# A change to a kernel

A Trainium2 kernel in raw Bass. Each change is traced through the code before it is run; then its result is given, and at the end why.

## The inputs

The reference program's inputs, by name, type and shape:

~~~text
x: float32 [2, 1024, 256]
cond_1024: float32 [2, 256]
L0_cond_router_w: float32 [8, 256]
L0_cond_router_t_w: float32 [8, 256]
L0_cond_router_bias: float32 [8]
L0_cond_sw1: float32 [512, 256]
L0_cond_sw3: float32 [512, 256]
L0_cond_sw2: float32 [256, 512]
L0_cond_rw1: float32 [8, 128, 256]
L0_cond_rw2: float32 [8, 256, 128]
L0_attn_inproj_f: float32 [256, 1024]
L0_attn_conv_w_f: float32 [512, 4]
L0_attn_conv_b_f: float32 [512]
L0_attn_xproj_f: float32 [512, 48]
L0_attn_dt_w_f: float32 [16, 512]
L0_attn_dt_b_f: float32 [512]
L0_attn_Alog_f: float32 [512, 16]
L0_attn_Dp_f: float32 [512]
L0_attn_outproj_f: float32 [512, 256]
L0_attn_inproj_b: float32 [256, 1024]
L0_attn_conv_w_b: float32 [512, 4]
L0_attn_conv_b_b: float32 [512]
L0_attn_xproj_b: float32 [512, 48]
L0_attn_dt_w_b: float32 [16, 512]
L0_attn_dt_b_b: float32 [512]
L0_attn_Alog_b: float32 [512, 16]
L0_attn_Dp_b: float32 [512]
L0_attn_outproj_b: float32 [512, 256]
L0_attn_gate_w: float32 [512, 256]
L0_attn_gate_b: float32 [256]
L0_attn_proj_w: float32 [256, 256]
L0_attn_proj_b: float32 [256]
L0_ffn_phi: float32 [256, 64, 32]
L0_ffn_W: float32 [64, 256, 256]
L0_ffn_b: float32 [64, 256]
~~~

## The kernel

This version passes the check below. Parts that the changes do not touch are left out, as marked.

~~~python
import itertools
from contextlib import ExitStack
import numpy as np
import concourse.bass as bass
from concourse import mybir
F32 = mybir.dt.float32
F32R = mybir.dt.float32r
ALU = mybir.AluOpType
ACT = mybir.ActivationFunctionType
AX_X = mybir.AxisListType.X
P = 128
BATCH, SEQ, DM = 2, 1024, 256
TOKENS = BATCH * SEQ
CT = 512
KC = DM // P
# ... lines 16 to 21 stand in the diff
    return mm
def wait(eng, semaphore, value):
    if isinstance(value, int) and value <= 0:
        return
    eng.wait_ge(semaphore, value)
def moe_phase(nc, a, cond, ahead):
    with ExitStack() as ctx:
        def sb(name, shape, dtype=F32):
            return ctx.enter_context(nc.sbuf_tensor("moe_" + name, shape, dtype))
        def ps(name, shape):
            return ctx.enter_context(nc.psum_tensor("moe_" + name, shape, F32))
        def sem(name):
            return ctx.enter_context(nc.semaphore("moe_" + name))
        NT = TOKENS // P
        CB, NC = SEQ // CT, TOKENS // CT
        TPB = SEQ // P
        HB = 4
        xT = sb("xT", [P, KC, TOKENS])
        sw1, sw3 = sb("sw1", [P, KC, SHARED]), sb("sw3", [P, KC, SHARED])
        sw2 = sb("sw2", [P, SU, DM])
        rw1, rw2 = sb("rw1", [P, KC, EXPERTS * P]), sb("rw2", [P, EXPERTS, DM])
        x_s = [sb(f"x_s{i}", [P, KC, TOKENS], F32R) for i in range(2)]
        w1_s = [sb(f"w1_s{i}", [P, KC, UNITS * P], F32R) for i in range(2)]
# ... lines 45 to 51 stand in the diff
                  (sw2[:], w2_s, (slice(0, SU), slice(None)))]
        SPLITS += [(rw1[:, k, :], w1_s, (k, slice(SHARED, UNITS * P))) for k in range(KC)]
        SPLITS += [(rw2[:, e:e + SU, :], w2_s, (slice(SU + e, 2 * SU + e), slice(None))) for e in range(0, EXPERTS, SU)]
        SPLITS += [(xT[:, :, c * CT:(c + 1) * CT], x_s, (slice(None), slice(c * CT, (c + 1) * CT))) for c in range(1, NC)]
        X0, SW1, SW3, SW2, RW1, RW2, X1 = 1, 2, 3, 4, 6, 8, 9
# ... lines 57 to 95 stand in the diff
                  for flat in (sw3[:].rearrange("p k c -> p (k c)"), sw2[:].rearrange("p u c -> p (u c)"),
                               rw2_flat[:, 0:KC * CT], rw2_flat[:, KC * CT:2 * KC * CT])]
        raw_in, fold_done = sem("raw_in"), sem("fold_done")
        block = ctx.enter_context(nc.Block())
        @block.sync
        def _(sp):
            def load_raw(d):
                wait(sp, fold_done, len(pieces) * d)
                sp.dma_start(raw[:], a["inwu"][d]).then_inc(raw_in, 16)
                sp.dma_start(rw1[:].rearrange("p k c -> p (k c)"), a["convw"][d].partition_broadcast(P)).then_inc(raw_in, 16)
            def store_folded(d):
                sp.wait_ge(fold_done, len(pieces) * (d + 1))
# ... lines 108 to 127 stand in the diff
                if c == 2:
                    for cc in range(KC):
                        sp.wait_ge(stored[0][cc], 2 * 16)
                    ahead.load_tokens(sp, cond, 0)
                for cc in range(KC):
                    sp.wait_ge(second_read, KC * c + cc + 1)
                    sp.dma_start(cond[2 * b, :, cc, h * CT:(h + 1) * CT], out_sb[:, cc, :]
                                 ).then_inc(stored[0][cc], 16)
                    sp.wait_ge(turned_back, KC * c + cc + 1)
                    sp.dma_start(cond[2 * b + 1, :, cc, (CB - 1 - h) * CT:(CB - h) * CT], rev_sb[:, cc, :]
                                 ).then_inc(stored[1][cc], 16)
                if c < 2:
                    store_folded(c)
                if c == 0:
                    load_raw(1)
            for slot in stored[0] + stored[1]:
                sp.wait_ge(slot, 16 * NC)
# ... lines 145 to 194 stand in the diff
                            wait(pe, second_read, KC * c)
                        mm = split_products(nc, second[:, cc, :], [w[:, u, cc * P:(cc + 1) * P] for w in w2_s],
                                            [h[:, u % HB, :] for h in hid_s], u == 0, u == UNITS - 1)
                        if u == UNITS - 1:
                            mm.then_inc(second_done, 1)
# ... lines 200 to 212 stand in the diff
            def high(s):
                if s == 0:
                    act.wait_ge(loaded_x[0], 16)
                elif s < X1 - 1:
                    act.wait_ge(loaded_w[(0, 1, 2, 3, 3, 4, 4)[s - 1]], 16)
# ... lines 218 to 229 stand in the diff
                    act.wait_ge(hid_used, (UNITS - 1) * c + u - HB + 1)
                else:
                    wait(act, second_done, KC * c)
                nc.scalar.activation(hid_s[0][:, u % HB, :], hid[:, u % 2, :], ACT.Copy).then_inc(hid_high, 1)
            def chunk(c, first_chunk=False):
                for u in range(UNITS):
                    act.wait_ge(first_done, 2 * (UNITS * c + u) + 1)
# ... lines 237 to 244 stand in the diff
                for cc in range(KC):
                    act.wait_ge(second_done, KC * c + cc + 1)
                    wait(act, stored[0][cc], 16 * c)
                    wait(act, turned_back, KC * (c - 1) + cc + 1)
                    nc.scalar.activation(out_sb[:, cc, :], second[:, cc, :], ACT.Copy,
                                         scale=1.0 / (1 + TOP_K)).then_inc(second_read, 1)
            chunk(0, first_chunk=True)
            with act.Fori(1, NC) as c:
                chunk(c)
# ... lines 254 to 259 stand in the diff
            for d in range(2):
                pool.wait_ge(raw_in, 2 * 16 * (d + 1))
                wait(pool, ahead.folded, len(pieces) * 16 * d)
                for i, piece in enumerate(pieces):
                    half, c = divmod(i, KC)
                    own = slice(half * DC // 2, (half + 1) * DC // 2)
                    columns = raw[:, c, :].rearrange("p (d c) -> p d c", d=DC)[:, own].unsqueeze(2)
                    nc.gpsimd.tensor_tensor(piece, columns.to_broadcast([P, DC // 2, TAPS, P]), taps_wide[:, own], ALU.mult
                                            ).then_inc(fold_done, 1)
        @block.vector
        def _(dve):
            links = [0]
            def link(ins):
# ... lines 273 to 335 stand in the diff
DC = DIN // P
GROUPS = 2 * BATCH
HALVES = SEQ // CT
D32 = 32
NG, NJ, NI = P // D32, NST * D32 // P, P // D32
PERIODS = GROUPS * DC
UPP = NJ * NI
UNITS_ALL = PERIODS * UPP
# ... lines 344 to 359 left out
def pe_chores(k, p, r):
    n = k + 1
    more, done = n < GROUPS, k > 0
    if r == 0:
        step = [("t", k, p + 1)] if p + 1 < DC else [("t", n, 0)] if more else []
# ... lines 365 to 393 left out
class GateLoads:
    def __init__(self, nc, ctx):
        self.weights = ctx.enter_context(nc.sbuf_tensor("gate_weights", [P, 2 * KC, DM], F32))
        self.bias = ctx.enter_context(nc.sbuf_tensor("gate_bias", [P, KC], F32))
        self.loaded = ctx.enter_context(nc.semaphore("gate_loaded"))
    def load(self, sp, a):
        for dst, name in ((self.weights, "gatew"), (self.bias, "gateb")):
            sp.dma_start(dst[:], a[name]).then_inc(self.loaded, 16)
class FirstLoads:
    def __init__(self, nc, ctx, fold):
        def sb(name, shape):
            return ctx.enter_context(nc.sbuf_tensor("scan_" + name, shape, F32))
# ... lines 406 to 418 left out
    def load_vectors(self, sp, a):
        for dst, name in ((self.vec, "vecs"), (self.neg_a, "alog"), (self.one_row, "one_row"), (self.xw, "xw"), (self.dtw, "dtw"),
                          (self.taps, "taps")):
            sp.dma_start(dst[:], a[name]).then_inc(self.vecs, 16)
# ... lines 423 to 431 left out
def mamba_phase(nc, a, cond, bc_rows, dd_rows, y_all, ahead):
    with ExitStack() as ctx:
        def sb(name, shape):
            return ctx.enter_context(nc.sbuf_tensor("scan_" + name, shape, F32))
        def ps(name, shape):
            return ctx.enter_context(nc.psum_tensor("scan_" + name, shape, F32))
        def sem(name):
            return ctx.enter_context(nc.semaphore("scan_" + name))
# ... lines 440 to 444 left out
        ident, sel = sb("ident", [P, P]), sb("sel", [P, D32])
# ... lines 446 to 487 left out
        def step_add(engine, eng, w):
            eng.wait_ge(soft, (HALVES + 2) * (w + 1))
            freed(eng, *(("t", *divmod(w, DC), h) for h in range(HALVES)))
            engine.tensor_tensor(dd[:, 0, :], dd[:, 0, :], dd[:, 1, :], ALU.add).then_inc(delta_done, 1)
        def step_du(engine, eng, w):
# ... lines 493 to 495 left out
            engine.tensor_tensor(dd[:, 1, :], dd[:, 0, :], uc[:, k % 2, dc, :], ALU.mult).then_inc(du_done, 1)
# ... lines 497 to 501 left out
        def _(sp):
# ... lines 503 to 505 left out
            def load_rows(k, j):
# ... lines 507 to 511 left out
                for i in range(2):
                    src = bc_rows[k][i * NST + NG * j:i * NST + NG * (j + 1), :]
                    sp.dma_start(bc[:, j, i, :], src.unsqueeze(0).to_broadcast([D32, NG, SEQ])).then_inc(bc_in[j], 16)
# ... lines 515 to 518 left out
            def load_rep(w, i):
# ... lines 520 to 526 left out
                src = dd_rows[w % 2][i * D32:(i + 1) * D32].rearrange("d k t -> d (k t)")
                sp.dma_start(rep[:, e % REPS].rearrange("p k t -> p (k t)"),
                             src.unsqueeze(1).to_broadcast([D32, NG, 2 * SEQ])).then_inc(rep_in[e % REPS], 16)
# ... lines 530 to 540 left out
            for dst, name in ((ident, "ident"), (sel, "sel")):
                sp.dma_start(dst[:], a[name]).then_inc(consts_in, 16)
# ... lines 543 to 591 left out
        def _(pe):
# ... lines 593 to 612 left out
            def first_in_proj(dc, h):
                out, done = claim(("u", 0, dc, h))
# ... lines 615 to 617 left out
                mm.then_inc(done, 1)
# ... lines 619 to 627 left out
            def x_proj(k, h):
                out, done = claim(("x", k, h))
# ... lines 630 to 633 left out
                mm.then_inc(done, 1)
            def step_size(k, dc, h):
                out, done = claim(("t", k, dc, h))
                freed(pe, *(("x", k, i) for i in range(HALVES)))
                nc.tensor.matmul(out, dtw[:, k % 2, dc * P:(dc + 1) * P], dbl[0:DTR + 1, h * CT:(h + 1) * CT],
                                 start=True, stop=True).then_inc(done, 1)
            def z_gate(k, dc, h):
                out, done = claim(("z", k, dc, h))
# ... lines 642 to 646 left out
                mm.then_inc(done, 1)
            def out_proj(k, cc, h):
                out, done = claim(("o", k, cc, h))
# ... lines 650 to 654 left out
                mm.then_inc(done, 1)
# ... lines 656 to 697 left out
        def _(act):
# ... lines 699 to 707 left out
            def first_conv(dc, h):
                x, free = ready(act, "u", 0, dc, h)
                nc.scalar.activation(u0[:, dc, TAPS - 1 + h * CT:TAPS - 1 + (h + 1) * CT], x, ACT.Copy).then_inc(u0_done, 1)
                nc.scalar.activation(uc[:, 0, dc, h * CT:(h + 1) * CT], x, ACT.Identity, scale=taps[:, dc, TAPS - 1:TAPS],
                                     bias=vec[:, 0, 0, dc:dc + 1]).then_inc(free, 1)
# ... lines 713 to 902 left out
NEXP, SLOTS = 64, 32
NP = NEXP * SLOTS
NCH = NP // CT
MT = SEQ // P
# ... lines 907 to 909 left out
def mix_phase(nc, a, y_all, x1_rows, x1_stored, kept, gates):
    xt_s, xm_s = kept["xt_s"], kept["xm_s"]
    with ExitStack() as ctx:
        def sb(name, shape):
            return ctx.enter_context(nc.sbuf_tensor("mix_" + name, shape, F32))
        def ps(name, shape):
            return ctx.enter_context(nc.psum_tensor("mix_" + name, shape, F32))
        def sem(name):
            return ctx.enter_context(nc.semaphore("mix_" + name))
        NC, CB = TOKENS // CT, SEQ // CT
        gw, gb, loaded_w = gates.weights, gates.bias, gates.loaded
# ... lines 921 to 931 left out
        whole = sb("whole", [P, 2, CT])
# ... lines 933 to 937 left out
        loaded_x = [sem(f"loaded_x{b}") for b in range(BATCH)]
# ... lines 939 to 941 left out
        turned, turn_high, low_done = (sem(n) for n in ("turned", "turn_high", "low_done"))
# ... lines 943 to 993 left out
        def _(pe):
# ... lines 995 to 1004 left out
            def project(c):
                pe.wait_ge(y_done, KC * (c + 1))
                for cc in range(KC):
                    if c >= 1:
                        pe.wait_ge(res_done, KC * (c - 1) + cc + 1)
                    for k in range(KC):
                        mm = nc.tensor.matmul(pp[:, cc, :], pw[:, k, cc * P:(cc + 1) * P], y[:, c % 2, k, :],
                                              start=(k == 0), stop=(k == KC - 1))
                    mm.then_inc(proj_mm, 1)
            def turn(g):
# ... lines 1015 to 1021 left out
                for q in range(4):
                    cc, m = q % 2, 2 * j + q // 2
                    src = x1[:, cc, b * SEQ:(b + 1) * SEQ] if kind == 0 else xm_t[:, cc, b, :]
                    mm = nc.tensor.transpose(tr[:, g % 2, q * P:(q + 1) * P], src[:, m * P:(m + 1) * P], kept["ident"][:])
# ... lines 1026 to 1041 left out
        def _(act):
# ... lines 1043 to 1060 left out
            def turned_out(g):
# ... lines 1062 to 1067 left out
                else:
                    high = nc.scalar.activation(xm_s[0][:, b, 2 * j:2 * j + 2, :],
# ... lines 1070 to 1129 left out
        def _(dve):
            links = [2]
            def link(ins):
                links[0] += 1
                ins.then_inc(chain, 1)
                dve.wait_ge(chain, links[0])
# ... lines 1136 to 1146 left out
            def threshold(b, ccs):
                def each(step):
                    for cc in ccs:
                        step(cc, stat[:, KC * b + cc, :]).then_inc(chain, 1)
# ... lines 1151 to 1192 left out
            for j in range(TG):
# ... lines 1194 to 1198 left out
                nc.vector.tensor_tensor(xm_s[1][tile], tr[:, g % 2, :].rearrange("p (m d) -> p m d", m=2),
                                        xm_s[0][tile].bitcast(F32), ALU.subtract).then_inc(turn_read[g % 2], 1)
# ... lines 1201 to 1205 left out
def ffn_phase(nc, a, x1_rows, kept, out):
    xt_s, xm_s, half_sum, phi, phi_s, ident = (kept[n] for n in ("xt_s", "xm_s", "half_sum", "phi", "phi_s", "ident"))
    loaded_phi, phi_split = kept["loaded_phi"], kept["phi_split"]
    with ExitStack() as ctx:
        def sb(name, shape, dtype=F32):
            return ctx.enter_context(nc.sbuf_tensor("ffn_" + name, shape, dtype))
        def ps(name, shape):
            return ctx.enter_context(nc.psum_tensor("ffn_" + name, shape, F32))
        def sem(name):
            return ctx.enter_context(nc.semaphore("ffn_" + name))
# ... lines 1216 to 1229 left out
        part = sb("part", [P, NCH, MT, BATCH])
        den, rden = sb("den", [P, MT, BATCH]), sb("rden", [P, MT, BATCH])
# ... lines 1232 to 1239 left out
        tanh_done, split_done, exp_done = sem("tanh_done"), sem("split_done"), sem("exp_done")
# ... lines 1241 to 1251 left out
        def _(sp):
# ... lines 1253 to 1256 left out
            def chunk(c, final=False):
                for j in range(JT):
                    sp.wait_ge(y_mm, JT * (c - 1) + j + 1)
                    sp.dma_start(wt[:, j], a["ew"][bass.ds(c * JT + j, 1)].rearrange("o p n k e -> (o p) n k e")
                                 ).then_inc(w_loaded[j], 16)
                sp.wait_ge(y_sb, JT * c)
                sp.dma_start(ebias[:], a["ebias"][:, bass.ds(c * JT, JT), :]).then_inc(loaded_b, 16)
                if not final:
                    sp.wait_ge(phi_split, c + 1)
                    sp.dma_start(phi[:], a["phi"][:, :, bass.ds((c + 1) * CT, CT)]).then_inc(loaded_phi, 16)
# ... lines 1267 to 1284 left out
        def _(pe):
            def logits(c, m):
# ... lines 1287 to 1307 left out
            def gather(c, m, b):
                pe.wait_ge(split_done, 2 * (MT * c + m) + 2)
# ... lines 1310 to 1334 left out
            def experts(c, j, first):
# ... lines 1336 to 1342 left out
                elif j == 1:
                    pe.wait_ge(et_act if first else et_dve, MT * (c + 1))
# ... lines 1345 to 1347 left out
                for b in range(BATCH):
                    for k in range(KC):
                        for n in range(XPT):
                            mm = nc.tensor.matmul(bank[n * SLOTS:(n + 1) * SLOTS, b * DM:(b + 1) * DM],
                                                  slots[:, b, k, j * P + n * SLOTS:j * P + (n + 1) * SLOTS],
                                                  wt[:, j, n, k, :], start=(k == 0), stop=(k == KC - 1),
                                                  tile_position=(0, n * SLOTS))
                mm.then_inc(y_mm, 1)
            def chunk(c, first):
                for m in range(MT):
                    logits(c, m)
                    if not first:
                        combine(c - 1, m)
                    if m >= 1:
                        tile_rest(c, m - 1, first)
                tile_rest(c, MT - 1, first)
                for j in range(JT):
                    experts(c, j, first)
# ... lines 1366 to 1371 left out
        def _(act):
            def turn_out(c, m):
                act.wait_ge(et_turned, 2 * (MT * c + m) + 1)
                wait(act, out_done, MT * (c - 1) + m + 1)
                nc.scalar.activation(et[:, 0, :, m * P:(m + 1) * P], tb[:].rearrange("p (j s) -> p j s", j=JT),
                                     ACT.Copy).then_inc(et_act, 1)
            def chunk(c, final=False):
                for m in range(MT):
                    t = MT * c + m
                    wait(act, diff_done, t - 1)
                    for b in range(BATCH):
                        act.wait_ge(l_done, BATCH * t + b + 1)
                        nc.scalar.activation(lsb[:, m % 2, b, :], lg[:, b, :], ACT.Copy).then_inc(l_copied, 1)
                    act.wait_ge(diff_done, t + 1)
                    nc.scalar.activation(tanh[:], tanh[:], ACT.Tanh, scale=0.5
                                         ).then_inc(tanh_done, 1)
                    if m >= 1:
                        turn_out(c, m - 1)
                    act.wait_ge(nm_ready, t + 1)
                    wait(act, et_turned, 2 * (t - 1))
                    for b in range(BATCH):
                        nc.scalar.activation(ex[:, m % 2, b, :], lsb[:, m % 2, b, :], ACT.Exp,
                                             bias=nmax[:, bass.ds(c + 1, 1), m, b],
                                             accum_out=part[:, bass.ds(c, 1), m, b]).then_inc(exp_done, 1)
                    nc.scalar.activation(alpha[:, bass.ds(c, 1), m, :], drop[:, bass.ds(c, 1), m, :], ACT.Exp
                                         ).then_inc(alpha_done, 1)
                turn_out(c, MT - 1)
                act.wait_ge(slots_step, 2 * MT * (c + 1) - 1)
                wait(act, y_mm, JT * c)
                for cc in range(KC):
                    nc.scalar.activation(slots[:, 0, cc, :], sl[:, 0, cc, :], ACT.Identity, scale=-0.5,
                                         bias=half_sum[:, cc, 0:1]).then_inc(sl_act, 1)
                if not final:
                    act.wait_ge(loaded_phi, 16 * (c + 2))
                    act.wait_ge(l_done, BATCH * MT * (c + 1))
                    nc.scalar.activation(phi_s[0][:], phi[:], ACT.Copy).then_inc(phi_high, 1)
# ... lines 1408 to 1417 left out
        def _(dve):
            links = [0]
            def link(ins):
                links[0] += 1
                ins.then_inc(chain, 1)
                dve.wait_ge(chain, links[0])
# ... lines 1424 to 1429 left out
            def add_output(c, m, last=False):
# ... lines 1431 to 1433 left out
                for b in range(BATCH):
                    step = nc.vector.scalar_tensor_tensor(acc[:, m, b, :], acc[:, m, b, :], alpha[:, bass.ds(c, 1), m, b],
                                                          bank[:, b * DM:(b + 1) * DM], ALU.mult, ALU.add)
                step.then_inc(acc_done, 1)
            def chunk(c, first=False, final=False):
                for m in range(MT):
                    t = MT * c + m
                    dve.wait_ge(l_copied, BATCH * (t + 1))
                    nc.vector.tensor_reduce(lmax[:, m, :], lsb[:, m % 2], AX_X, ALU.max, negate=True).then_inc(small, 1)
# ... lines 1443 to 1447 left out
                    nc.vector.tensor_tensor(drop[:, bass.ds(c, 1), m, :], nmax[:, bass.ds(c + 1, 1), m, :],
                                            nmax[:, bass.ds(c, 1), m, :], ALU.subtract).then_inc(nm_ready, 1)
                    wait(dve, split_done, 2 * t)
# ... lines 1451 to 1456 left out
                    nc.vector.tensor_copy(tanh_s[0][:, m % 2, :], tanh[:]).then_inc(split_done, 1)
                    dve.wait_ge(split_done, 2 * t + 1)
                    nc.vector.tensor_tensor(tanh_s[1][:, m % 2, :], tanh[:], tanh_s[0][:, m % 2, :].bitcast(F32),
                                            ALU.subtract).then_inc(split_done, 1)
# ... lines 1461 to 1489 left out
            for c in range(1, NCH):
                link(nc.vector.tensor_tensor(den[:], den[:], alpha[:, c], ALU.mult))
                link(nc.vector.tensor_tensor(den[:], den[:], part[:, c], ALU.add))
            link(nc.vector.reciprocal(rden[:], den[:]))
            for m in range(MT):
# ... lines 1495 to 1497 left out
                for b in range(BATCH):
                    last = nc.vector.scalar_tensor_tensor(xres[:, m % 2, b, :], acc[:, m, b, :], rden[:, m, b:b + 1],
                                                          xres[:, m % 2, b, :], ALU.mult, ALU.add)
                last.then_inc(res_done, 1)
def ffn_inputs(i):
    g = {k: np.asarray(v) for k, v in i.items()}
    w = g["L0_ffn_W"].reshape(NP // P, XPT, KC, P, DM).transpose(0, 3, 1, 2, 4)
    b = g["L0_ffn_b"].reshape(NP // P, XPT, 1, DM)
    return {
        "phi": rows(g["L0_ffn_phi"].reshape(DM, NP)), "ew": np.ascontiguousarray(w),
        "ebias": np.broadcast_to(b, (NP // P, XPT, SLOTS, DM)).reshape(NP // P, P, DM).transpose(1, 0, 2),
    }
CONST = {
    "ident": np.eye(P, dtype=np.float32),
    "sel": np.repeat(np.eye(D32, dtype=np.float32), P // D32, axis=0),
    "one_row": np.eye(XROWS, dtype=np.float32)[:, DTR:DTR + 1],
    "tri": np.broadcast_to(np.tril(np.ones((EXPERTS, EXPERTS), np.float32), -1)[None], (P, EXPERTS, EXPERTS)),
}
def rows(w, k=P):
    w = np.asarray(w)
# ... lines 1518 to 1526 stand in the diff
        "rw2T": np.ascontiguousarray(g["L0_cond_rw2"].transpose(2, 0, 1)),
    }
def mix_and_ffn(nc, a, y_all, x1_rows, out, gates):
    with ExitStack() as ctx:
        kept = {name: ctx.enter_context(nc.sbuf_tensor(name, shape, F32)) for name, shape in (
            ("ident", [P, P]),
            ("phi", [P, KC, CT]),
            ("half_sum", [P, KC, BATCH]),
        )}
        for name, shape in (("xt_s", [P, KC, BATCH, SEQ]), ("xm_s", [P, BATCH, MT, DM]), ("phi_s", [P, KC, CT])):
            kept[name] = [ctx.enter_context(nc.sbuf_tensor(f"{name}{i}", shape, F32R)) for i in range(2)]
        for name in ("loaded_phi", "phi_split"):
            kept[name] = ctx.enter_context(nc.semaphore(name))
        x1_stored = [ctx.enter_context(nc.semaphore(f"x1_stored{q}")) for q in range(2)]
        mix_phase(nc, a, y_all, x1_rows, x1_stored, kept, gates)
        ffn_phase(nc, a, x1_rows, kept, out)
def build(nc, a, out):
    cond = nc.dram_tensor("cond", [GROUPS, P, KC, SEQ], F32).ap()
    bc_rows = nc.dram_tensor("bc_rows", [GROUPS, 2 * NST, SEQ], F32).ap()
    dd_rows = nc.dram_tensor("dd_rows", [2, P, 2, SEQ], F32).ap()
# ... lines 1547 to 1549 left out
    with ExitStack() as outer:
# ... lines 1551 to 1554 left out
        gates = GateLoads(nc, outer)
# ... lines 1556 to 1567 left out
~~~

## The check

Each version is built for the chip and then run in the instruction-level simulator with its race detector on. The run must end, and the outputs must be finite and agree with the reference within bounds. A version can fail by a data race, a semaphore race, a deadlock, NaN or inf, wrong values, a read of memory that it has not written, or a refusal by the build. The simulator fills memory that was never written with NaN and refuses most reads of bytes that still belong to an earlier tile.

## Change 1, to the kernel above

~~~diff
--- before.py
+++ after.py
@@ -16,6 +16,7 @@
 SHARED, EXPERTS, EXPERT_H, TOP_K = 512, 8, 128, 2
 SU = SHARED // P
 UNITS = SU + EXPERTS
+E32 = 32
 def split_products(nc, out, lhs, rhs, first, last):
     for i, (x, y) in enumerate(((0, 0), (0, 1), (1, 0))):
         mm = nc.tensor.matmul(out, lhs[x], rhs[y], start=first and i == 0, stop=last and i == 2)
@@ -45,7 +46,7 @@
         w3_s = [sb(f"w3_s{i}", [P, KC, SHARED], F32R) for i in range(2)]
         w2_s = [sb(f"w2_s{i}", [P, UNITS, DM], F32R) for i in range(2)]
         hid_s = [sb(f"hid_s{i}", [P, HB, CT], F32R) for i in range(2)]
-        comb_s = [sb(f"comb_s{i}", [P, CT // P, EXPERTS], F32R) for i in range(2)]
+        gates_s = sb("gates_s", [P, 2, CT], F32R)
         ident_s = sb("ident_s", [P, P], F32R)
         SPLITS = [(xT[:, :, 0:CT], x_s, (slice(None), slice(0, CT))),
                   (sw1[:], w1_s, (slice(None), slice(0, SHARED))), (sw3[:], w3_s, (slice(None), slice(None))),
@@ -57,39 +58,42 @@
         def part(s, i):
             _, parts, (rows, cols) = SPLITS[s]
             return parts[i][:, rows, cols]
-        rout = sb("rout", [P, KC, EXPERTS])
-        rout_t = sb("rout_t", [P, KC, EXPERTS])
+        rout = sb("rout", [P, KC, E32])
+        rout_t = sb("rout_t", [P, KC, E32])
         temb = sb("temb", [P, KC, BATCH])
-        temb_wide = sb("temb_wide", [P, KC, BATCH, P])
         bias = sb("bias", [P, EXPERTS])
         ident, tri = sb("ident", [P, P]), sb("tri", [P, EXPERTS, EXPERTS])
-        t_logit = sb("t_logit", [P, BATCH, EXPERTS])
-        prob, score, mask, comb = (sb(n, [P, NT, EXPERTS]) for n in ("prob", "score", "mask", "comb"))
+        t_logit, logit_sb = sb("t_logit", [P, 1]), sb("logit_sb", [P, CT])
+        prob, score, mask = (sb(n, [P, NT, EXPERTS]) for n in ("prob", "score", "mask"))
+        comb_wide = sb("comb_wide", [P, NT, E32])
+        comb = comb_wide[:, :, 0:EXPERTS]
         gt, eq = (sb(n, [P, NT, EXPERTS, EXPERTS]) for n in ("gt", "eq"))
         rank = sb("rank", [P, NT, EXPERTS])
         den, rden, big, half = (sb(n, [P, NT]) for n in ("den", "rden", "big", "half"))
         act_h = sb("act_h", [P, 2, CT])
         hid = sb("hid", [P, 2, CT])
-        out_sb, rev_sb = sb("out_sb", [P, KC, CT]), sb("rev_sb", [P, KC, CT])
+        out_sb, rev_sb = (t[:].rearrange("p t a b -> p (t a b)").rearrange("p (k t) -> p k t", k=KC) for t in (gt, eq))
         scratch = sb("scratch", [P, 8])
         first = ps("first", [P, 3, 2, CT])
         second = ps("second", [P, KC, CT])
-        loaded_router = sem("loaded_router")
+        loaded_router, loaded_ident = sem("loaded_router"), sem("loaded_ident")
         loaded_x = [sem(f"loaded_x{c}") for c in range(NC)]
         loaded_w = [sem(f"loaded_w{n}") for n in ("sw1", "sw3", "sw2", "rw1", "rw2")]
-        high_done, split_done = sem("high_done"), sem("split_done")
+        high_done, split_done, sw1_split = sem("high_done"), sem("split_done"), sem("sw1_split")
         ident_done, hid_high, hid_split = sem("ident_done"), sem("hid_high"), sem("hid_split")
         loaded_tri = sem("loaded_tri")
-        wide_made, logits_done, probs_done = sem("wide_made"), sem("logits_done"), sem("probs_done")
+        logits_done, logits_out, logits_turned, probs_done = (sem(n) for n in (
+            "logits_done", "logits_out", "logits_turned", "probs_done"))
         chain = sem("chain")
-        t_done, summed, comb_ready = sem("t_done"), sem("summed"), sem("comb_ready")
+        t_done, t_copied, padded, comb_ready = sem("t_done"), sem("t_copied"), sem("padded"), sem("comb_ready")
+        gates_turned, gates_ready = sem("gates_turned"), sem("gates_ready")
         first_done, act_done = sem("first_done"), sem("act_done")
         hid_done, hid_used = sem("hid_done"), sem("hid_used")
         second_done, second_read = sem("second_done"), sem("second_read")
         turned_back = sem("turned_back")
         stored = [[sem(f"stored{d}_{cc}") for cc in range(KC)] for d in range(2)]
-        logits = first[:, 2, 1, 0:NT * EXPERTS].rearrange("p (t e) -> p t e", e=EXPERTS)
-        t_part = first[:, 1, 1, 0:BATCH * EXPERTS].rearrange("p (b e) -> p b e", e=EXPERTS)
+        by_expert, by_token = second[:, 0, :], second[:, 1, :]
+        t_part, turned = first[:, 2, 1, 0:1], first[:, 1, 1, :]
         raw, taps_wide = sw1, rw1[:].rearrange("p k (d t c) -> p (k d) t c", d=DC // KC, t=TAPS)
         rw2_flat = rw2[:].rearrange("p e c -> p (e c)")
         pieces = [flat.rearrange("p (d t c) -> p d t c", d=DC // KC, t=TAPS)
@@ -108,20 +112,30 @@
                 for i, piece in enumerate(pieces):
                     half, c = divmod(i, KC)
                     sp.dma_start(ahead.fold[d][:, half * DC // 2:(half + 1) * DC // 2, c], piece).then_inc(ahead.folded, 16)
+            def load_x(c):
+                sp.dma_start(xT[:, :, c * CT:(c + 1) * CT], a["xT"][:, :, c * CT:(c + 1) * CT]).then_inc(loaded_x[c], 16)
+            weights = ((sw1, a["sw1T"]), (sw3, a["sw3T"]), (sw2, a["sw2T"]), (rw1, a["rw1T"]), (rw2, a["rw2T"]))
+            def load_w(i):
+                dst, src = weights[i]
+                sp.dma_start(dst[:], src).then_inc(loaded_w[i], 16)
             for dst, src in ((temb, a["temb_T"]), (rout_t, a["router_t_T"]), (rout, a["router_T"])):
                 sp.dma_start(dst[:], src).then_inc(loaded_router, 16)
-            for c in range(NC):
-                sp.dma_start(xT[:, :, c * CT:(c + 1) * CT], a["xT"][:, :, c * CT:(c + 1) * CT]).then_inc(loaded_x[c], 16)
+            load_x(0)
+            load_w(0)
+            for c in range(1, NC):
+                load_x(c)
+            sp.dma_start(ident[:], a["ident"]).then_inc(loaded_ident, 16)
+            load_w(1)
+            load_w(2)
             sp.dma_start(bias[:], a["router_bias"].partition_broadcast(P)).then_inc(loaded_tri, 16)
-            for dst, src in ((tri, a["tri"]), (ident, a["ident"])):
-                sp.dma_start(dst[:], src).then_inc(loaded_tri, 16)
-            for i, (dst, src) in enumerate(((sw1, a["sw1T"]), (sw3, a["sw3T"]), (sw2, a["sw2T"]), (rw1, a["rw1T"]),
-                                            (rw2, a["rw2T"]))):
-                sp.dma_start(dst[:], src).then_inc(loaded_w[i], 16)
+            sp.dma_start(tri[:], a["tri"]).then_inc(loaded_tri, 16)
+            load_w(3)
+            load_w(4)
             ahead.load_vectors(sp, a)
             ahead.load_z_weights(sp, a, 0)
             ahead.load_raw_weights(sp, a)
-            sp.wait_ge(split_done, len(SPLITS))
+            sp.wait_ge(split_done, len(SPLITS) - 1)
+            sp.wait_ge(sw1_split, 1)
             load_raw(0)
             for c in range(NC):
                 b, h = divmod(c, CB)
@@ -145,50 +159,70 @@
         @block.tensor
         def _(pe):
             pe.wait_ge(loaded_router, 3 * 16)
-            pe.wait_ge(wide_made, 1)
-            for b in range(BATCH):
+            for c in range(NC):
                 for k in range(KC):
-                    mm = nc.tensor.matmul(t_part[:, b, :], temb_wide[:, k, b, :], rout_t[:, k, :],
-                                          start=(k == 0), stop=(k == KC - 1))
+                    mm = nc.tensor.matmul(t_part[c * E32:(c + 1) * E32], rout_t[:, k, :], temb[:, k, c // CB:c // CB + 1],
+                                          start=(k == 0), stop=(k == KC - 1), tile_position=(0, c * E32))
             mm.then_inc(t_done, 1)
-            for t in range(NT):
-                if t % (CT // P) == 0:
-                    pe.wait_ge(loaded_x[t * P // CT], 16)
+            for c in range(NC):
+                pe.wait_ge(loaded_x[c], 16)
                 for k in range(KC):
-                    mm = nc.tensor.matmul(logits[:, t, :], xT[:, k, t * P:(t + 1) * P], rout[:, k, :],
-                                          start=(k == 0), stop=(k == KC - 1))
+                    mm = nc.tensor.matmul(by_expert[c * E32:(c + 1) * E32, :], rout[:, k, :], xT[:, k, c * CT:(c + 1) * CT],
+                                          start=(k == 0), stop=(k == KC - 1), tile_position=(0, c * E32))
             mm.then_inc(logits_done, 1)
-            pe.wait_ge(ident_done, 1)
-            def chunk(c, first_chunk=False):
-                xs = [[x_s[i][:, k, bass.ds(c * CT, CT)] for i in range(2)] for k in range(KC)]
-                def hidden(u):
-                    if first_chunk:
-                        pe.wait_ge(split_done, SW3 if u < SU else RW1)
-                        if u == 1:
-                            pe.wait_ge(summed, 1)
-                    elif u == 0:
-                        pe.wait_ge(split_done, X1 + c - 1)
-                    if u == SU:
-                        pe.wait_ge(comb_ready, 2 * (c + 1))
+            def turn_logits():
+                pe.wait_ge(loaded_ident, 16)
+                pe.wait_ge(logits_out, 1)
+                for t in range(CT // P):
+                    mm = nc.tensor.transpose(by_token[:, t * P:(t + 1) * P], logit_sb[:, t * P:(t + 1) * P], ident[:])
+                mm.then_inc(logits_turned, 1)
+            def turn_gates():
+                pe.wait_ge(comb_ready, 1)
+                pe.wait_ge(hid_done, 3 + 2)
+                for t in range(CT // P):
+                    for c in range(NC):
+                        mm = nc.tensor.matmul(turned[c * E32:(c + 1) * E32, t * P:(t + 1) * P],
+                                              comb_wide[:, c * CT // P + t, :], ident[:], start=True, stop=True,
+                                              tile_position=(0, c * E32))
+                mm.then_inc(gates_turned, 1)
+            def chunk(c):
+                xs = [[x_s[i][:, k, c * CT:(c + 1) * CT] for i in range(2)] for k in range(KC)]
+                def value(u):
+                    if c == 0:
+                        if u == 0:
+                            pe.wait_ge(sw1_split, 1)
+                        if u >= SU:
+                            pe.wait_ge(split_done, RW1 - 1)
+                        if u == SU:
+                            pe.wait_ge(gates_ready, 2)
+                    if u == 0:
+                        pe.wait_ge(split_done, X0 if c == 0 else X1 + c - 2)
                     pe.wait_ge(hid_done, UNITS * c + u + 1)
-                    value, factor = first[:, u % 3, 0, :], first[:, u % 3, 1, :]
                     for k in range(KC):
-                        mm = split_products(nc, value, [w[:, k, u * P:(u + 1) * P] for w in w1_s], xs[k], k == 0, k == KC - 1)
+                        mm = split_products(nc, first[:, u % 3, 0, :], [w[:, k, u * P:(u + 1) * P] for w in w1_s], xs[k],
+                                            k == 0, k == KC - 1)
                     mm.then_inc(first_done, 1)
+                def factor(u):
+                    out = first[:, u % 3, 1, :]
                     if u < SU:
+                        if c == 0 and u == 0:
+                            pe.wait_ge(split_done, SW3 - 1)
+                        if c == 0 and u == 2:
+                            pe.wait_ge(t_copied, 1)
                         for k in range(KC):
-                            mm = split_products(nc, factor, [w[:, k, u * P:(u + 1) * P] for w in w3_s], xs[k],
+                            mm = split_products(nc, out, [w[:, k, u * P:(u + 1) * P] for w in w3_s], xs[k],
                                                 k == 0, k == KC - 1)
                     else:
-                        for t in range(CT // P):
-                            for i in range(2):
-                                gates = comb_s[i][:, t, u - SU:u - SU + 1].to_broadcast([P, P])
-                                mm = nc.tensor.matmul(factor[:, t * P:(t + 1) * P], gates, ident_s[:],
-                                                      start=(i == 0), stop=(i == 1))
+                        row = c * E32 + u - SU
+                        for i in range(2):
+                            mm = nc.tensor.matmul(out, ident_s[:, row:row + 1].to_broadcast([P, P]), gates_s[:, i, :],
+                                                  start=(i == 0), stop=(i == 1))
                     mm.then_inc(first_done, 1)
                 def project(u):
-                    if first_chunk:
-                        pe.wait_ge(split_done, SW2 if u < SU else RW2)
+                    if c == 0:
+                        pe.wait_ge(split_done, SW2 - 1 if u < SU else RW2 - 1)
+                        if u == 0:
+                            pe.wait_ge(probs_done, 1)
                     pe.wait_ge(hid_split, UNITS * c + u + 1)
                     for cc in range(KC):
                         if u == 0:
@@ -200,13 +234,21 @@
                         elif cc == KC - 1:
                             mm.then_inc(hid_used, 1)
                 for u in range(UNITS):
-                    hidden(u)
+                    if c == 0 and u == SU:
+                        turn_gates()
+                        project(u - 2)
+                        value(u)
+                        factor(u)
+                        continue
+                    value(u)
+                    if c == 0 and u == 0:
+                        turn_logits()
+                    factor(u)
                     if u >= 2:
                         project(u - 2)
                 project(UNITS - 2)
                 project(UNITS - 1)
-            chunk(0, first_chunk=True)
-            with pe.Fori(1, NC) as c:
+            for c in range(NC):
                 chunk(c)
         @block.scalar
         def _(act):
@@ -218,12 +260,21 @@
                 else:
                     act.wait_ge(loaded_x[s - X1 + 2], 16)
                 nc.scalar.activation(part(s, 0), SPLITS[s][0], ACT.Copy).then_inc(high_done, 1)
-            for s in range(SW3):
-                high(s)
-            act.wait_ge(loaded_tri, 3 * 16)
+            high(X0 - 1)
+            high(SW1 - 1)
+            act.wait_ge(t_done, 1)
+            nc.scalar.activation(t_logit[:], t_part, ACT.Copy).then_inc(t_copied, 1)
+            act.wait_ge(t_copied, 1)
+            act.wait_ge(logits_done, 1)
+            nc.scalar.activation(logit_sb[:], by_expert, ACT.Identity, bias=t_logit[:]).then_inc(logits_out, 1)
+            high(SW3 - 1)
+            act.wait_ge(loaded_ident, 16)
             nc.scalar.activation(ident_s[:], ident[:], ACT.Copy).then_inc(ident_done, 1)
-            act.wait_ge(summed, 1)
-            nc.scalar.activation(prob[:], score[:], ACT.Sigmoid).then_inc(probs_done, 1)
+            high(SW2 - 1)
+            act.wait_ge(logits_turned, 1)
+            nc.scalar.activation(prob[:].rearrange("p (c t) e -> p t c e", c=NC),
+                                 by_token.rearrange("p (t c e) -> p t c e", c=NC, e=E32)[:, :, :, 0:EXPERTS], ACT.Sigmoid
+                                 ).then_inc(probs_done, 1)
             def high_hidden(c, u):
                 act.wait_ge(hid_done, UNITS * c + u + 1 + 3)
                 if u >= HB:
@@ -237,8 +288,8 @@
                     act.wait_ge(hid_done, UNITS * c + u + 2)
                     nc.scalar.activation(act_h[:, u % 2, :], first[:, u % 3, 0, :],
                                          ACT.Silu if u < SU else ACT.Gelu).then_inc(act_done, 1)
-                    if first_chunk and SW3 + u < len(SPLITS):
-                        high(SW3 + u)
+                    if first_chunk and SW2 + u < len(SPLITS):
+                        high(SW2 + u)
                     if u >= 1:
                         high_hidden(c, u - 1)
                 high_hidden(c, UNITS - 1)
@@ -254,6 +305,8 @@
         @block.gpsimd
         def _(pool):
             for s in range(len(SPLITS)):
+                if s == SW1 - 1:
+                    continue
                 pool.wait_ge(high_done, s + 1)
                 nc.gpsimd.tensor_tensor(part(s, 1), SPLITS[s][0], part(s, 0).bitcast(F32), ALU.subtract
                                         ).then_inc(split_done, 1)
@@ -273,63 +326,67 @@
                 links[0] += 1
                 ins.then_inc(chain, 1)
                 dve.wait_ge(chain, links[0])
-            dve.wait_ge(loaded_router, 3 * 16)
-            nc.vector.tensor_copy(temb_wide[:], temb[:].unsqueeze(3).to_broadcast([P, KC, BATCH, P])
-                                  ).then_inc(wide_made, 1)
             nc.vector.memset(scratch[:], 0.0).then_inc(hid_done, 3)
-            dve.wait_ge(t_done, 1)
-            link(nc.vector.tensor_copy(t_logit[:], t_part))
-            dve.wait_ge(logits_done, 1)
-            for b in range(BATCH):
-                step = nc.vector.tensor_tensor(score[:, b * TPB:(b + 1) * TPB, :], logits[:, b * TPB:(b + 1) * TPB, :],
-                                               t_logit[:, b, :].unsqueeze(1).to_broadcast([P, TPB, EXPERTS]), ALU.add)
-            step.then_inc(summed, 1)
-            dve.wait_ge(loaded_tri, 3 * 16)
+            nc.vector.memset(comb_wide[:], 0.0).then_inc(padded, 1)
+            dve.wait_ge(high_done, SW1)
+            nc.vector.tensor_tensor(part(SW1 - 1, 1), SPLITS[SW1 - 1][0], part(SW1 - 1, 0).bitcast(F32), ALU.subtract
+                                    ).then_inc(sw1_split, 1)
+            def product(c, u):
+                dve.wait_ge(first_done, 2 * (UNITS * c + u) + 2)
+                dve.wait_ge(act_done, UNITS * c + u + 1)
+                wait(dve, hid_split, UNITS * c + u - 1)
+                nc.vector.tensor_tensor(hid[:, u % 2, :], act_h[:, u % 2, :], first[:, u % 3, 1, :], ALU.mult
+                                        ).then_inc(hid_done, 1)
+            def low_hidden(c, u):
+                dve.wait_ge(hid_high, UNITS * c + u + 1)
+                nc.vector.tensor_tensor(hid_s[1][:, u % HB, :], hid[:, u % 2, :], hid_s[0][:, u % HB, :].bitcast(F32),
+                                        ALU.subtract).then_inc(hid_split, 1)
+            dve.wait_ge(loaded_tri, 2 * 16)
             dve.wait_ge(probs_done, 1)
             link(nc.vector.tensor_tensor(score[:], prob[:], bias[:].unsqueeze(1).to_broadcast([P, NT, EXPERTS]), ALU.add))
             other = score[:].unsqueeze(2).to_broadcast([P, NT, EXPERTS, EXPERTS])
             own = score[:].unsqueeze(3).to_broadcast([P, NT, EXPERTS, EXPERTS])
             link(nc.vector.tensor_tensor(gt[:], other, own, ALU.is_gt))
+            product(0, 0)
             link(nc.vector.tensor_tensor(eq[:], other, own, ALU.is_equal))
+            low_hidden(0, 0)
+            product(0, 1)
             link(nc.vector.tensor_tensor(eq[:], eq[:], tri[:].unsqueeze(1).to_broadcast([P, NT, EXPERTS, EXPERTS]), ALU.mult))
             link(nc.vector.tensor_tensor(gt[:], gt[:], eq[:], ALU.add))
+            low_hidden(0, 1)
+            product(0, 2)
             link(nc.vector.tensor_reduce(rank[:], gt[:], AX_X, ALU.add))
             link(nc.vector.tensor_scalar(mask[:], rank[:], float(TOP_K), None, ALU.is_lt))
-            link(nc.vector.tensor_tensor(comb[:], prob[:], mask[:], ALU.mult))
-            link(nc.vector.tensor_reduce(den[:], comb[:], AX_X, ALU.add))
+            dve.wait_ge(padded, 1)
+            link(nc.vector.tensor_tensor(comb, prob[:], mask[:], ALU.mult))
+            link(nc.vector.tensor_reduce(den[:], comb, AX_X, ALU.add))
             link(nc.vector.tensor_scalar(big[:], den[:], 1e-9, None, ALU.is_gt))
             link(nc.vector.tensor_scalar(half[:], big[:], -1.0 / TOP_K, 1.0 / TOP_K, ALU.mult, ALU.add))
+            low_hidden(0, 2)
+            product(0, 3)
             link(nc.vector.tensor_scalar(den[:], den[:], 1e-9, None, ALU.add))
             link(nc.vector.reciprocal(rden[:], den[:]))
             link(nc.vector.tensor_tensor(rden[:], rden[:], big[:], ALU.mult))
-            link(nc.vector.tensor_tensor(comb[:], comb[:], rden[:].unsqueeze(2).to_broadcast([P, NT, EXPERTS]), ALU.mult))
+            link(nc.vector.tensor_tensor(comb, comb, rden[:].unsqueeze(2).to_broadcast([P, NT, EXPERTS]), ALU.mult))
             link(nc.vector.tensor_tensor(mask[:], mask[:], half[:].unsqueeze(2).to_broadcast([P, NT, EXPERTS]), ALU.mult))
-            link(nc.vector.tensor_tensor(comb[:], comb[:], mask[:], ALU.add))
-            def chunk(c):
-                wait(dve, first_done, 2 * UNITS * c)
-                whole = comb[:, bass.ds(c * (CT // P), CT // P), :]
-                nc.vector.tensor_copy(comb_s[0][:], whole).then_inc(comb_ready, 1)
-                dve.wait_ge(comb_ready, 2 * c + 1)
-                nc.vector.tensor_tensor(comb_s[1][:], whole, comb_s[0][:].bitcast(F32), ALU.subtract
-                                        ).then_inc(comb_ready, 1)
-                def low_hidden(u):
-                    dve.wait_ge(hid_high, UNITS * c + u + 1)
-                    nc.vector.tensor_tensor(hid_s[1][:, u % HB, :], hid[:, u % 2, :], hid_s[0][:, u % HB, :].bitcast(F32),
-                                            ALU.subtract).then_inc(hid_split, 1)
-                for u in range(UNITS):
-                    dve.wait_ge(first_done, 2 * (UNITS * c + u) + 2)
-                    dve.wait_ge(act_done, UNITS * c + u + 1)
-                    wait(dve, hid_split, UNITS * c + u - 1)
-                    nc.vector.tensor_tensor(hid[:, u % 2, :], act_h[:, u % 2, :], first[:, u % 3, 1, :],
-                                            ALU.mult).then_inc(hid_done, 1)
-                    if u >= 1:
-                        low_hidden(u - 1)
-                low_hidden(UNITS - 1)
+            nc.vector.tensor_tensor(comb, comb, mask[:], ALU.add).then_inc(comb_ready, 1)
+            dve.wait_ge(gates_turned, 1)
+            nc.vector.tensor_copy(gates_s[:, 0, :], turned).then_inc(gates_ready, 1)
+            dve.wait_ge(gates_ready, 1)
+            nc.vector.tensor_tensor(gates_s[:, 1, :], turned, gates_s[:, 0, :].bitcast(F32), ALU.subtract
+                                    ).then_inc(gates_ready, 1)
+            low_hidden(0, 3)
+            def chunk(c, done=0):
+                for u in range(done, UNITS):
+                    product(c, u)
+                    if u > done or (u and not done):
+                        low_hidden(c, u - 1)
+                low_hidden(c, UNITS - 1)
                 for cc in range(KC):
                     dve.wait_ge(second_read, KC * c + cc + 1)
                     wait(dve, stored[1][cc], 16 * c)
                     nc.vector.tensor_copy(rev_sb[:, cc, :], out_sb[:, cc, ::-1]).then_inc(turned_back, 1)
-            chunk(0)
+            chunk(0, done=SU)
             with dve.Fori(1, NC) as c:
                 chunk(c)
 DIN, NST, DTR, TAPS = 512, 16, 16, 4
@@ -1518,9 +1575,11 @@
     return np.ascontiguousarray(w.reshape(w.shape[0] // k, k, -1).transpose(1, 0, 2))
 def moe_inputs(i):
     g = {k: np.asarray(v) for k, v in i.items()}
+    def padded(w):
+        return rows(np.pad(w, ((0, E32 - EXPERTS), (0, 0))).T)
     return {
         "xT": rows(g["x"].reshape(TOKENS, DM).T), "temb_T": rows(g["cond_1024"].T),
-        "router_T": rows(g["L0_cond_router_w"].T), "router_t_T": rows(g["L0_cond_router_t_w"].T),
+        "router_T": padded(g["L0_cond_router_w"]), "router_t_T": padded(g["L0_cond_router_t_w"]),
         "router_bias": g["L0_cond_router_bias"],
         "sw1T": rows(g["L0_cond_sw1"].T), "sw3T": rows(g["L0_cond_sw3"].T), "sw2T": rows(g["L0_cond_sw2"].T),
         "rw1T": rows(g["L0_cond_rw1"].transpose(2, 0, 1).reshape(DM, -1)),
~~~

### Trace

1. Hunks in diff order.
 - `E32 = 32`; `comb_s` gives way to `gates_s` [P,2,CT] F32R.
 - `rout` and `rout_t` become 32 wide. `temb_wide` goes, `logit_sb` and `comb_wide` come, and `out_sb`/`rev_sb` become views of `gt`/`eq`.
 - Semaphores `loaded_ident`, `sw1_split`, `logits_out`, `logits_turned`, `t_copied`, `padded`, `gates_turned`, `gates_ready` are new; `wide_made` and `summed` go.
 - PSUM views: `by_expert` = second bank 0, `by_token` = second bank 1, `t_part` in first[2,1], `turned` = first[1,1].
 - Sync: load order, and the wait before `load_raw(0)`.
 - Tensor: router by column tiles, `turn_logits`, `turn_gates`, unrolled chunks.
 - Scalar: bias add, sigmoid from PSUM, shifted `high`.
 - Gpsimd skips s=1. Vector takes that split and interleaves routing with units 0 to 3.
 - Host: padded router weights.

2. Split counts. SPLITS has 11 entries: x0, sw1, sw3, sw2, rw1 twice, rw2 twice, x1 to x3. Gpsimd skips index 1, so `split_done` reads 1 after x0, 2 after sw3, 3 after sw2, 5 after rw1, 7 after rw2 and 8, 9, 10 after x1 to x3. The waits are X0=1, SW3-1=2, SW2-1=3, RW1-1=5, RW2-1=7, and X1+c-2=8, 9, 10. All match. Sync waits `len(SPLITS) - 1` = 10 and `sw1_split` 1 before overwriting sw1 and rw1. Scalar calls high 0, 1, 2, 3, then SW2+u = 4 to 10 for u = 0 to 6, so `high_done` still equals s+1. The vector split waits `high_done` 2, which also orders the scalar write of `w1_s[0]` before the tensor read.

3. Router shapes. `padded` takes [8,256] to [32,256], then to [128,2,32], which fits `rout`. Each matmul has K=128 and M=32 and writes partitions 32c to 32c+31 with `tile_position=(0, c * E32)`. Four chunks fill all 128 partitions, padding rows with zero. `start` clears bits only in its own bank and quadrant, as the Trainium skill's PSUM page gives it, so chunks do not disturb one another. `t_part` row 32c+e uses batch c//CB, matching token chunk c. The increment on the last matmul covers the earlier ones, since matmuls complete in program order.

4. Logits. Scalar copies `t_part` after `t_done`, waits on its own `t_copied`, then waits `logits_done` and writes `logit_sb` with the per-partition bias. Every row was written, so no NaN enters. Transpose t puts chunk c, expert e at column 128t+32c+e of `by_token`. The input view `(t c e)` reads it so, and the output view `(c t)` stores token tile 4c+t. That is the token order which `comb_wide[:, c * CT // P + t, :]` reads later.

5. PSUM reuse. Could `project(0)` overwrite the logit banks too soon? It waits `probs_done`, after the sigmoid read; the earlier read of bank 6 precedes it on scalar. Bank 5 (`t_part`) is rewritten by factor(2), which waits `t_copied`. `turned` is the bank of factor(1); `turn_gates` waits `hid_done` 3+2=5, that is the memset's 3 plus products 0 and 1, so the product read is over. Factor(4) returns to that bank after value(4) waited `gates_ready` 2, when both vector reads are done. While vector reads bank 3, tensor can issue only project(2), in banks 6 and 7.

6. Deadlock, first chunk. value(0) needs `sw1_split`, `split_done` 1 and `hid_done` 1 (memset gives 3). `turn_logits` needs `logits_out`, which scalar gives without needing value(0). The sigmoid then frees vector for score and gt.
 - product(0,0) needs first_done 2 and act_done 1: `hid_done` 4.
 - low_hidden(0,0) needs `hid_high` 1, made at scalar u=1 after value(1), which has no blocked wait. product(0,1) gives 5.
 - low_hidden(0,1) needs scalar u=2, hence value(2); that follows factor(1) freely.
 - product(0,2) gives 6. low_hidden(0,2) needs scalar u=3, hence value(3) after project(0), whose `hid_split` 1 is already there.
 - product(0,3) needs factor(3), issued before project(1).

7. Does high_hidden(3) close a cycle? Scalar issues it at u=4, after first_done 9, which is value(4). value(4) waits `gates_ready` 2. Vector raises both gate increments before calling `low_hidden(0, 3)`, and `comb_ready` needs only product(0,3). Tensor reaches `turn_gates`, then project(2) with `hid_split` 3, then value(4). So scalar proceeds, `hid_high` reaches 4 and vector continues. project(3) comes at u=5 with `hid_split` 4. No cycle.

8. Vector remainder. `chunk(0, done=SU)` runs products 4 to 11; at u=4 the low half is skipped, as low_hidden(0,3) is already done; at u=5 it does unit 4, and the last call does unit 11. With done=0, u=0 skips and u=1 does unit 0, as before. A middle trip, c=1, u=0: tensor waits `hid_done` 13 = 3+10, so product 9 has left the same bank pair. The last, c=3, u=11, waits 48 = 3+45, so unit 44 is through and its bank, 44%3 = 47%3, is free.

9. `pe.wait_ge(ident_done, 1)` is gone; who orders `ident_s` for tensor? Scalar writes it before the sigmoid on its strict FIFO queue, and tensor waits `probs_done` in project(0) before factor(4). Sigmoid completion follows the earlier copy under in-order execution, the same assumption that counted `high_done` rests on. That closes it.

10. Gates. `turn_gates` forms comb_wide.T times ident, so row 32c+e holds chunk c's gate for expert e. The padding columns of `comb_wide` are zeroed by the memset, with `dve.wait_ge(padded, 1)` before comb is written. Vector writes both F32R halves. The stationary operand is column row = 32c+u-4 of `ident_s` repeated, which selects that row over 512 tokens: one bank. Rows of other chunks are finite, so multiplying by zero is harmless. Nothing rewrites `gates_s`, so later chunks need no wait.

11. Aliases. `gt` and `eq` hold 16*8*8 = 1024 floats, equal to KC*CT. Scalar's first write to `out_sb` follows second_done, which follows `comb_ready`, which follows the linked rank reduction. `rev_sb` is written by vector after linked reads of eq. Whether `[:, cc, ::-1]` acts alike on a view rests on ordinary slicing. Space shrinks: 10240 B saved by out, rev and `temb_wide`, against about 8 KiB added.

12. Loads. `loaded_tri` now has two DMAs and vector waits 32. `ident` has its own semaphore, waited for by tensor and by scalar. Each new semaphore has one incrementing source.

13. No fault found. The riskiest access is `turned` in the factor bank, closed by `pe.wait_ge(hid_done, 3 + 2)` before it and `pe.wait_ge(gates_ready, 2)` after it. The likely outcome is a pass, with residual doubt on builder rules for the one-column matmul and the views.

Verdict before the run: it passes the check (chance of passing: 87 in 100).

### Result

The version passed the check.

## Why change 1 passed

A near version deadlocked:

~~~text
DeadlockException: Deadlock detected!
simulate(): machine quiescent with 15 timeline(s) still parked — deadlock:
  Core 0: DVE waits for ACT, ACT waits for PE, PE waits for DVE.
  The program has branches, so an instruction said to be still to come may never run.
  Core 0: DVE is stuck at I-1447 (TensorTensor, kernel.py:342): moe_hid_high (Sem122) is 3 and must be >= 4. ACT I-1096 (Activation
~~~

From that version to this one:

~~~diff
--- before.py
+++ after.py
@@ -371,5 +371,4 @@
             link(nc.vector.tensor_tensor(mask[:], mask[:], half[:].unsqueeze(2).to_broadcast([P, NT, EXPERTS]), ALU.mult))
             nc.vector.tensor_tensor(comb, comb, mask[:], ALU.add).then_inc(comb_ready, 1)
-            low_hidden(0, 3)
             dve.wait_ge(gates_turned, 1)
             nc.vector.tensor_copy(gates_s[:, 0, :], turned).then_inc(gates_ready, 1)
@@ -377,4 +376,5 @@
             nc.vector.tensor_tensor(gates_s[:, 1, :], turned, gates_s[:, 0, :].bitcast(F32), ALU.subtract
                                     ).then_inc(gates_ready, 1)
+            low_hidden(0, 3)
             def chunk(c, done=0):
                 for u in range(done, UNITS):
~~~

The tight place is the first chunk around unit 4, where gate preparation sits between Vector's products. Tensor issues `turn_gates()`, then `project(u - 2)` for unit 2, then `value(4)`, which runs `pe.wait_ge(gates_ready, 2)`. Scalar issues `high_hidden(c, u - 1)` for unit 3 only in its trip u=4, after `act.wait_ge(first_done, 2 * (UNITS * c + u) + 1)`, which is 9 and comes from `value(4)`. So `hid_high` cannot reach 4 until both gate halves are written.

The passing version puts `low_hidden(0, 3)` after the two `gates_ready` increments. Nothing Vector does before them needs more than `hid_high` 3, and of Vector's increments `project(2)` itself waits only for `hid_split` 3, already raised by `low_hidden(0, 2)`.

The near version calls `low_hidden(0, 3)` before `dve.wait_ge(gates_turned, 1)`. Its message has DVE stuck with `moe_hid_high` at 3, needing 4, which is that call's `dve.wait_ge(hid_high, UNITS * c + u + 1)`. ACT's wait is cut off in the message and is likely `first_done` 9; PE's is likely `gates_ready` 2. That closes the reported ring DVE, ACT, PE. The rule comes from the code: an in-order engine must not wait for something that needs one of its own later instructions.

The trace in hindsight. Step 7 decided it: it asked whether `high_hidden(3)` closes a cycle, traced it through first_done 9 and `gates_ready` 2, and closed it with the increments raised before `low_hidden(0, 3)`. The near version's message agrees with that chain: it shows the `hid_high` wait for 4 and names the same three engines, though the waits of ACT and PE are not in the printed part. Step 13 puts the `turned` bank first, but the placement in step 7 is the one that a run shows breaking.

The recounted splits (10 plus one on `sw1_split`), the waits 13 and 48, and the 1024 floats of the aliases hold.

Step 11 leaned on an assumption about reversed slicing of a view, and step 13 doubted builder rules for the one-column matmul. The pass settles both for the build and simulator; chip behaviour was not run.

To carry over. When a serial preparation is interleaved with a pipelined loop across in-order engines, trace each moved call's wait back through the other engines, and check that it needs no increment which its own engine issues later.
